# A change to a kernel

A Trainium2 kernel in raw Bass for eight cores. Each change is traced through the code before it is run; then its result is given, and at the end why.

## The inputs

From the reference program:

~~~python
kernel_name = 'mk_cond_resid_d2_seqx_r2_cf0125'
_drawn_inputs = setup_inputs
def setup_inputs(seed: int=0):
    np.random.seed(seed)
    _w = jnp.asarray
    def _rec_inputs():
        import jax
        import jax.numpy as jnp
        _rk = jax.random.key(seed)
        x = -7.109e-05 + 0.9999 * jax.random.normal(jax.random.fold_in(_rk, 1), (128, 128, 1024), jnp.float32)
        _lenS = 128 - jax.random.randint(jax.random.fold_in(_rk, 7), (128,), 0, max(1, 128 // 4) + 1, jnp.int32)
        _lenS2 = 128 - jax.random.randint(jax.random.fold_in(_rk, 8), (128,), 0, max(1, 128 // 4) + 1, jnp.int32)
        itok_B_0_7 = jax.random.randint(jax.random.fold_in(_rk, 11), (128,), 0, 8, jnp.int32)
        itok_B_0_6 = jax.random.randint(jax.random.fold_in(_rk, 12), (128,), 0, 7, jnp.int32)
        return (x, itok_B_0_7, itok_B_0_6)
    x, itok_B_0_7, itok_B_0_6 = _rec_inputs()
    def _L0_cond_setup():
        import jax, jax.numpy as jnp
        import numpy as np
        B, C, D, T, N_SUBJECTS = (128, 128, 128, 1024, 8)
        key = jax.random.key(seed)
        kx, ks, kw = jax.random.split(key, 3)
        x = jax.random.normal(kx, (B, C, T), dtype=jnp.float32)
        subjects = jax.random.randint(ks, (B,), 0, N_SUBJECTS, dtype=jnp.int64)
        weights = jax.random.normal(kw, (N_SUBJECTS, C, D), dtype=jnp.float32) * (1.0 / C ** 0.5)
        return {'x': x, 'subjects': subjects, 'weights': weights}
    _L0_cond_all = _L0_cond_setup()
    _L0_cond_in = {k: v for k, v in _L0_cond_all.items() if k in ('weights',)}
    del _L0_cond_all
    def _L1_cond_setup():
        import jax, jax.numpy as jnp
        import numpy as np
        B, T, D_IN, D_OUT = (16, 1024, 1024, 1024)
        N_ADAPTERS, RANK = (8, 16)
        key = jax.random.key(seed)
        k_x, k_w, k_a, k_b, k_s, k_idx = jax.random.split(key, 6)
        x = jax.random.normal(k_x, (B, T, D_IN), dtype=jnp.float32)
        W = jax.random.normal(k_w, (D_OUT, D_IN), dtype=jnp.float32) * (1.0 / np.sqrt(D_IN))
        A = jax.random.normal(k_a, (N_ADAPTERS, RANK, D_IN), dtype=jnp.float32) * 0.02
        Bm = jax.random.normal(k_b, (N_ADAPTERS, D_OUT, RANK), dtype=jnp.float32) * 0.02
        scalings = jnp.ones((N_ADAPTERS,), dtype=jnp.float32)
        adapter_idx = jax.random.randint(k_idx, (B,), 0, N_ADAPTERS, dtype=jnp.int32)
        return {'x': x, 'W': W, 'A': A, 'Bm': Bm, 'scalings': scalings, 'adapter_idx': adapter_idx}
    _L1_cond_all = _L1_cond_setup()
    _L1_cond_in = {k: v for k, v in _L1_cond_all.items() if k in ('W', 'A', 'Bm', 'scalings')}
    del _L1_cond_all
    return {'x': x, 'itok_B_0_7': itok_B_0_7, 'itok_B_0_6': itok_B_0_6, 'L0_cond_weights': _L0_cond_in['weights'], 'L1_cond_W': _L1_cond_in['W'], 'L1_cond_A': _L1_cond_in['A'], 'L1_cond_Bm': _L1_cond_in['Bm'], 'L1_cond_scalings': _L1_cond_in['scalings']}
def setup_inputs(seed=0):
    import zlib
    import numpy as np
    out = dict(_drawn_inputs(seed))
    spreads = {'L1_cond_scalings': (1.0, 0.2)}
    factors = {}
    for name, (base, spread) in spreads.items():
        noise = np.random.default_rng([zlib.crc32(name.encode()), seed]).standard_normal(out[name].shape)
        drawn = base * np.exp(spread * noise) if base else spread * noise
        out[name] = jnp.asarray(drawn.astype(out[name].dtype))
    for name, factor in factors.items():
        out[name] = (out[name] * factor).astype(out[name].dtype)
    return out
~~~

## The kernel

This version passes the check below. Parts that the changes do not touch are left out, as marked.

~~~python
from contextlib import ExitStack
import concourse.bass as bass
from concourse import mybir
ALU = mybir.AluOpType
ACT = mybir.ActivationFunctionType
F32 = mybir.dt.float32
F32R = mybir.dt.float32r
I32 = mybir.dt.int32
CORES = 8
# ... lines 10 to 16 stand in the diff
BLOCKS_M = ["B11", "B12", "B22", "B21"]
PRODUCTS = ["P1", "P2", "P5", "P4", "P6", "P7", "P3"]
RANKED = 4
# ... lines 20 to 22 left out
FIRST = [("P1", "B11", "b"), ("P2", "B21", "b"), ("P7", "B11", "c"), ("P4", "B21", "c"),
         ("P1", "B12", "a"), ("P2", "B22", "a"), ("P7", "B12", "b"), ("P4", "B22", "b")]
FIRST_LEFTS = ["P1", "P2", "P7", "P4"]
# ... lines 26 to 31 stand in the diff
    PAIRS, _, _, KH, C = x.shape
    HALF = wt.shape[-1]
    D = w0.shape[1]
# ... lines 35 to 50 stand in the diff
        def sb(name, shape, dt=F32, scope=ctx):
            return scope.enter_context(nc.sbuf_tensor(name, shape, dt))
        def sem(name):
# ... lines 54 to 62 stand in the diff
        left_lo = sb("left_lo", [P, LEFT_RING, KH, C], F32R)
        g_raw = sb("g_raw", [P, 2, D])
        g_now = sb("g_now", [P, 2, 2, 2, D], F32R)
        a_raw = sb("a_raw", [P, 2, KT * RANK])
# ... lines 67 to 83 stand in the diff
        ids_landed = sem("ids_landed")
        m_landed = {b: [sem(f"{b}_landed{h}") for h in range(2)] for b in BLOCKS_M}
# ... lines 86 to 106 left out
        z_done = sems("z_done", U_BLOCKS)
# ... lines 108 to 110 left out
        quad_hi_ready = [sem(f"quad_hi_ready{i}") for i in range(2)]
        quad_lo_ready = [sem(f"quad_lo_ready{i}") for i in range(2)]
        first_quad_hi_ready, first_quad_lo_ready = sem("first_quad_hi_ready"), sem("first_quad_lo_ready")
        b_hi_ready = [sem(f"b_hi_ready{s}") for s in range(2)]
        b_lo_ready = [sem(f"b_lo_ready{s}") for s in range(2)]
        r_part_saved, r_summed = sem("r_part_saved"), sem("r_summed")
        r_hi_ready = [sem(f"r_hi_ready{s}") for s in range(2)]
        r_lo_ready = [sem(f"r_lo_ready{s}") for s in range(2)]
        r_mixed = [sem(f"r_mixed{s}") for s in range(2)]
# ... lines 120 to 140 stand in the diff
            return quad_columns(i, i + 1, 2 + i)
        def x_block(name):
            return x_in[:, BLOCKS_X.index(name), :]
# ... lines 144 to 150 left out
        TABLE_OF = {"B11": "P1", "B21": "P2", "B12": "B12", "B22": "P3"}
        def wait_over(eng, name):
            for p in {"B11": ["P5"], "B12": ["P5", "P7"], "B22": ["P5", "P7", "P6"]}[name]:
                eng.wait_ge(table_hi[p], 2)
                eng.wait_ge(table_lo[p], 2)
            eng.wait_ge(t_ready["T4" if name == "B22" else "T2"], 2)
# ... lines 157 to 164 stand in the diff
            return z_out[:, m % Z_RING, :] if m < len(u_seq) - 1 else chain[:, 2, :]
        def wait_left_source(eng, n):
            g, p = seq[n]
            if g == 0:
                eng.wait_ge(x_landed["A21" if p == "P7" else LEFT[p]], 16)
            elif LEFT[p] in BLOCKS_X:
                eng.wait_ge(x_landed[LEFT[p]], 16 * (g + 1))
            else:
                eng.wait_ge(sum_ready[LEFT[p]], g)
        def wait_left_free(eng, n):
            if n >= LEFT_RING:
# ... lines 176 to 178 left out
                else:
                    eng.wait_ge(first_done, len(FIRST) - len(FIRST_LEFTS) + FIRST_LEFTS.index(p) + 1)
        def wait_table_source(eng, p, h):
            if p in TABLE_SUM:
                eng.wait_ge(t_ready[TABLE_SUM[p]], h + 1)
            elif TABLE_SOURCE[p] in m_biased:
                eng.wait_ge(m_biased[TABLE_SOURCE[p]], HK * (h + 1))
# ... lines 186 to 197 stand in the diff
            def load_x(name, g):
                if g:
                    p = {"A11": "P1", "A12": "P2", "A21": "P7", "A22": "P4"}[name]
                    sp.wait_ge(left_hi_ready[p], g)
                    sp.wait_ge(left_lo_ready[p], g)
                    if g > 1:
                        sp.wait_ge(sum_ready[{"A11": "S3", "A12": "S4", "A21": "S3", "A22": "S1"}[name]], g - 1)
                sp.dma_start(x_block(name), x[g, BLOCKS_X.index(name)].rearrange("p k c -> p (k c)")).then_inc(x_landed[name], 16)
# ... lines 206 to 208 left out
            def store_z(name, g):
                m = u_index(name, g)
                sp.wait_ge(z_copied[name], g + 1)
                sp.dma_start(out[2 * g + SAMPLE_OF[name], :, HALF_OF[name] * HALF:(HALF_OF[name] + 1) * HALF],
                             z_place(m)).then_inc(z_stored[m % Z_RING], 16)
# ... lines 214 to 217 left out
            for name in ("B21", "B12", "B22"):
# ... lines 219 to 222 left out
                if name == "B21":
                    load_x("A21", 0)
# ... lines 225 to 247 stand in the diff
        @block.gpsimd
        def _(pool):
            def gather(to, table_ap, which, b, landed, started=None):
# ... lines 251 to 270 left out
            def gather_b(s, g):
                if g:
                    pool.wait_ge(b_hi_ready[s], g)
                    pool.wait_ge(b_lo_ready[s], g)
                gather(b_raw[:, s, :], b_rows, 2, 2 * g + s, b_landed[s])
# ... lines 276 to 349 left out
            make_sum("S3", 1)
            gather_g(1)
# ... lines 352 to 361 stand in the diff
                    make_sum("S2", g + 1)
                    differ_a(g + 1)
# ... lines 364 to 367 left out
        def _(act):
            def split_left(n):
                if n < len(seq):
                    g, p = seq[n]
                    wait_left_source(act, n)
                    wait_left_free(act, n)
                    nc.scalar.copy(left_hi[:, n % LEFT_RING, :, :].rearrange("p k c -> p (k c)"), left_source(p))\
                      .then_inc(left_hi_ready[p], 1)
# ... lines 376 to 381 left out
            def save_p1(g):
# ... lines 383 to 385 left out
                else:
                    wait_over(act, "B12")
                nc.scalar.copy(by_piece(chain[:, 0, :]), acc_data("c")).then_inc(p1_saved, 1)
            def split_u(name, g):
                if g == 0:
                    act.wait_ge(first_done, 2 * FIRST_BLOCKS.index(name) + 2)
                    if name == "C21":
                        act.wait_ge(r_summed, 1)
                    source = acc_data(FIRST_ACCUMULATOR[name] if g == 0 else "c")
                elif name == "C11":
                    act.wait_ge(product_done["P2"], g)
                    source = acc_data("c")
                else:
                    act.wait_ge(c_summed[name], g)
                    source = by_piece(chain[:, {"C21": 0, "C12": 1, "C22": 2}[name], :])
                wait_u_free(act, name, g)
                nc.scalar.copy(by_piece(u_part(name, g, 0)), source).then_inc(u_hi_ready[name], 1)
            def split_piece(c):
                wait_u_free(act, "C12", PAIRS - 1)
                act.wait_ge(c_summed["C12"], PAIRS - 1 + c)
                nc.scalar.copy(by_piece(u_part("C12", PAIRS - 1, 0))[:, c, :], by_piece(chain[:, 1, :])[:, c, :])\
                  .then_inc(u_hi_ready["C12"], 1)
            def split_quads(group, g):
                if g == 1 and group == 0:
                    act.wait_ge(first_done, 4)
                elif g > 1:
                    for p in (("P1", "P2", "P5"), ("P4",))[group]:
                        act.wait_ge(product_done[p], g - 1)
                if group == 0:
# ... lines 415 to 426 stand in the diff
                    act.wait_ge(z_done["C12" if g > 2 else "C22"], g - 1)
                nc.scalar.copy(g_now[:, g % 2, :, 0, :], g_raw[:, :, :]).then_inc(g_hi_ready, 1)
            def split_b(s, g):
# ... lines 430 to 436 stand in the diff
                        act.wait_ge(product_done["P2"], g)
                    else:
                        act.wait_ge(first_done, 2)
                    source = acc_rank("c" if g else "b")
                else:
                    act.wait_ge(r_summed, g + 1)
# ... lines 443 to 449 stand in the diff
                    act.wait_ge(z_done["C12" if s == 0 else "C21" if g > 1 else "C22"], g)
                nc.scalar.copy(stack[:, s, :], r_mix_bank(s, g)).then_inc(stack_hi_ready[s], 1)
            def copy_z(name, g):
                m = u_index(name, g)
                act.wait_ge(z_done[name], g + 1)
                if m == len(u_seq) - 1:
                    act.wait_ge(u_lo_ready["C22"], PAIRS)
                elif m >= Z_RING:
                    act.wait_ge(z_stored[m % Z_RING], 16 * (m // Z_RING))
                else:
                    wait_over(act, "B11")
                nc.scalar.copy(z_place(m), z_bank(m)).then_inc(z_copied[name], 1)
            act.dma_start(ids[:, :], tokens).then_inc(ids_landed, 16)
            def first_pair():
# ... lines 464 to 475 left out
                split_u("C11", 0)
                split_r(0, 0)
# ... lines 478 to 495 stand in the diff
                split_b(1, 0)
# ... lines 497 to 510 stand in the diff
                fill_stack(1, g - 1)
# ... lines 512 to 518 stand in the diff
            def pair(g):
                n = len(FIRST_LEFTS) + len(PRODUCTS) * (g - 1) + AHEAD
                last = g == PAIRS - 1
                if g > 1:
                    pair_start(g)
                else:
# ... lines 525 to 547 stand in the diff
            first_pair()
            for g in range(1, PAIRS):
# ... lines 550 to 556 left out
        def _(dve):
            def split_left(n):
                if n < len(seq):
                    g, p = seq[n]
                    wait_left_source(dve, n)
                    wait_left_free(dve, n)
                    dve.wait_ge(left_hi_ready[p], lefts(p, g))
                    nc.vector.tensor_tensor(left_lo[:, n % LEFT_RING, :, :].rearrange("p k c -> p (k c)"), left_source(p),
                                            left_hi[:, n % LEFT_RING, :, :].rearrange("p k c -> p (k c)"), ALU.subtract)\
                      .then_inc(left_lo_ready[p], 1)
# ... lines 567 to 570 left out
                nc.vector.tensor_tensor(m_block("B11", h), m_block("B12", h), m_block("B11", h), ALU.subtract)\
                  .then_inc(t_ready["T1"], 1)
            def split_table(p, h):
                wait_table_source(dve, p, h)
                dve.wait_ge(table_hi[p], h + 1)
                hi, lo = [t[:, h * HK:(h + 1) * HK, :] for t in table(p)]
                nc.vector.tensor_tensor(lo, m_block(TABLE_SOURCE[p], h), hi, ALU.subtract).then_inc(table_lo[p], 1)
            def sum_chain(name, g):
                to, other, n, p = {"U2": (1, 0, "a", "P6"), "U3": (2, 0, "a", "P7"), "C22": (2, 2, "b", "P5"),
                                   "C21": (0, 0, "a", "P4"), "C12": (1, 1, "b", "P3")}[name]
                dve.wait_ge(product_done[p], g)
                if name in ("U2", "U3"):
                    dve.wait_ge(p1_saved, g)
                    if g > 1:
                        before = {"U2": "C12", "U3": "C22"}[name]
                        dve.wait_ge(u_hi_ready[before], g)
                        dve.wait_ge(u_lo_ready[before], g)
                    else:
                        wait_over(dve, {"U2": "B12", "U3": "B22"}[name])
                else:
                    dve.wait_ge(u2_ready if name == "C12" else u3_ready, g)
                ready = {"U2": u2_ready, "U3": u3_ready}.get(name) or c_summed[name]
                nc.vector.tensor_tensor(by_piece(chain[:, to, :]), acc_data(n), by_piece(chain[:, other, :]), ALU.add)\
                  .then_inc(ready, 1)
            def split_u(name, g):
                wait_u_free(dve, name, g)
                dve.wait_ge(u_hi_ready[name], g + 1)
                if name == "C11":
                    dve.wait_ge(r_hi_ready[0], g + 1)
                if g == 0 or name == "C11":
                    source = acc_data(FIRST_ACCUMULATOR[name] if g == 0 else "c")
                else:
                    source = by_piece(chain[:, {"C21": 0, "C12": 1, "C22": 2}[name], :])
                nc.vector.tensor_tensor(by_piece(u_part(name, g, 1)), source, by_piece(u_part(name, g, 0)), ALU.subtract)\
# ... lines 605 to 625 stand in the diff
                    dve.wait_ge(r_summed, g)
                nc.vector.tensor_copy(r_sum[:, 0, :], acc_rank("b")).then_inc(r_part_saved, 1)
            def sum_r(g):
                if g == 0:
                    dve.wait_ge(first_done, 4)
                    nc.vector.tensor_copy(r_sum[:, 1, :], acc_rank("c")).then_inc(r_summed, 1)
# ... lines 632 to 634 left out
                dve.wait_ge(r_lo_ready[1], g)
                nc.vector.tensor_tensor(r_sum[:, 1, :], acc_rank("a"), r_sum[:, 0, :], ALU.add).then_inc(r_summed, 1)
# ... lines 637 to 649 stand in the diff
            def sum_piece(c):
                dve.wait_ge(u2_ready, PAIRS - 1)
                dve.wait_ge(product_done["P3"], PAIRS - 1 + c)
                nc.vector.tensor_tensor(last_c[:, c, :], acc_data("b")[:, c, :], last_c[:, c, :], ALU.add)\
                  .then_inc(c_summed["C12"], 1)
            def split_piece(c):
                wait_u_free(dve, "C12", PAIRS - 1)
                dve.wait_ge(u_hi_ready["C12"], PAIRS + c)
# ... lines 658 to 664 stand in the diff
            dve.wait_ge(ident_ready, 2)
            def first_pair():
                split_left(0)
# ... lines 668 to 684 left out
                split_table("P3", 0)
                split_table("P3", 1)
# ... lines 687 to 703 stand in the diff
                split_table("P6", 0)
                split_b(1, 0)
                split_table("P6", 1)
# ... lines 707 to 714 stand in the diff
                split_table("P4", 1)
                split_g(1)
            def pair_start(g):
                n = len(FIRST_LEFTS) + len(PRODUCTS) * (g - 1) + AHEAD
                sum_chain("C12", g - 1)
                fill_stack(1, g - 1)
# ... lines 721 to 727 stand in the diff
                last = g == PAIRS - 1
# ... lines 729 to 732 left out
                split_left(n + 2)
# ... lines 734 to 752 stand in the diff
                    split_g(g + 1)
# ... lines 754 to 762 left out
                    split_piece(1)
# ... lines 764 to 770 stand in the diff
        @block.tensor
        def _(pe):
            mm = nc.tensor.matmul
            def multiply_last(to, n, p):
                hi, lo = table(p)
                for b in range(2):
                    for k in range(KH):
# ... lines 778 to 784 stand in the diff
            def multiply(to, n, i, p, ranked_from, starts, made=False, before=None):
                hi, lo = table(p)
                for k in range(KH):
# ... lines 788 to 790 left out
                    if before and k == before[0]:
# ... lines 792 to 802 stand in the diff
                return done
            def first_product(q):
                p, name, n = FIRST[q]
                left, right = FIRST_LEFTS.index(p), TABLE_OF[name]
# ... lines 807 to 813 left out
                if q in (2, 3):
                    pe.wait_ge(first_quad_hi_ready, q - 1)
                    pe.wait_ge(first_quad_lo_ready, q - 1)
                if q == 6:
                    pe.wait_ge(u_lo_ready["C11"], 1)
                    pe.wait_ge(r_lo_ready[0], 1)
                ranked_from = (HK, 0, 0, 0)[q] if q < 4 else KH
                done = multiply(acc[n], left, q % 2, right, ranked_from, q % 2 == 0, made=True,
# ... lines 822 to 829 stand in the diff
                i, n = PRODUCTS.index(p), seq.index((g, p))
                pe.wait_ge(left_hi_ready[p], lefts(p, g))
                pe.wait_ge(left_lo_ready[p], lefts(p, g))
                if i < RANKED:
# ... lines 834 to 846 stand in the diff
                    else:
                        pe.wait_ge(u_lo_ready["C12"], 1)
# ... lines 849 to 865 left out
            def mix_r(s, g):
                pe.wait_ge(r_hi_ready[s], g + 1)
                pe.wait_ge(r_lo_ready[s], g + 1)
                pe.wait_ge(g_lo_ready, g + 1)
# ... lines 870 to 876 stand in the diff
                done.then_inc(r_mixed[s], 1)
            def mix_u(name, g, pieces=1):
# ... lines 879 to 885 stand in the diff
                    before_g, before = u_seq[i - 2]
                    pe.wait_ge(z_copied[before], before_g + 1)
                for c in range(pieces):
                    cols = slice(c * HALF // pieces, (c + 1) * HALF // pieces)
                    pe.wait_ge(u_hi_ready[name], g + 1 + c)
                    pe.wait_ge(u_lo_ready[name], g + 1 + c)
# ... lines 892 to 903 stand in the diff
                    mm(z_ps[:, 0, 0:P], ident[:, :], ident[:, :], start=True, stop=True)
            def first_pair():
# ... lines 906 to 911 left out
                mix_r(1, 0)
# ... lines 913 to 958 stand in the diff
def kernel(x, itok_B_0_7, itok_B_0_6, L0_cond_weights, L1_cond_W, L1_cond_A, L1_cond_Bm, L1_cond_scalings):
    import numpy as np
    import concourse.bacc as bacc
    from concourse.bass_utils import run_bass_kernel_spmd
    x, W, A, Bm = (np.asarray(a) for a in (x, L1_cond_W, L1_cond_A, L1_cond_Bm))
    w0, scalings = np.asarray(L0_cond_weights), np.asarray(L1_cond_scalings)
    subjects, adapters = np.asarray(itok_B_0_7), np.asarray(itok_B_0_6)
    NB, C, T = x.shape
    NA, RANK, _ = A.shape
    O = W.shape[0]
    per, KT = NB // CORES, T // P
    x_t = np.ascontiguousarray(x.reshape(NB // 2, 2, C, 2, KT // 2, P).transpose(0, 1, 3, 5, 4, 2)
# ... lines 971 to 980 stand in the diff
        tokens = np.concatenate([np.tile(subjects[mine], (P, 1)), np.tile(adapters[mine], (P, 1)), partition], axis=1)
        maps.append({"x": x_t[core * per // 2:(core + 1) * per // 2], "tokens": np.ascontiguousarray(tokens),
# ... lines 983 to 989 left out
~~~

## The check

Each version is built for the chip and then run in the instruction-level simulator with its race detector on. The run must end, and the outputs must be finite and agree with the reference within bounds. A version can fail by a data race, a semaphore race, a deadlock, NaN or inf, wrong values, a read of memory that it has not written, or a refusal by the build. The simulator fills memory that was never written with NaN and refuses most reads of bytes that still belong to an earlier tile.

## Change 1, to the kernel above

~~~diff
--- before.py
+++ after.py
@@ -10,7 +10,6 @@
 P = 128
 BANK = 512
 LEFT_RING = 5
-U_RING = 3
 Z_RING = 2
 WARM_UP = 14
 BLOCKS_X = ["A11", "A12", "A21", "A22"]
@@ -26,6 +25,10 @@
 FIRST_ACCUMULATOR = {"C11": "b", "C21": "c", "C12": "a", "C22": "b"}
 FIRST_BLOCKS = ["C11", "C21", "C12", "C22"]
 U_BLOCKS = ["C11", "C22", "C21", "C12"]
+U_HOMES = ["C11", "C12", "C21"]
+MIXED_FIRST = ["C11", "C12", "C21", "C22"]
+MIXED = ["C22", "C21", "C11", "C12"]
+MIXED_LAST = ["C11", "C22", "C21", "C12"]
 SAMPLE_OF = {"C11": 0, "C12": 0, "C21": 1, "C22": 1}
 HALF_OF = {"C11": 1, "C12": 0, "C21": 1, "C22": 0}
 def cond_resid_kernel(nc, x, tokens, w0, wt, a_rows, b_rows, out):
@@ -35,16 +38,16 @@
     NB = 2 * PAIRS
     KT = 2 * KH
     RANK = a_rows.shape[1] // KT
-    QUAD = 2 * RANK
     O = 2 * HALF
     PIECE = HALF // 2
-    COPIES = P // QUAD
-    SPARE = QUAD + PIECE
+    COPIES = P // RANK
+    QUARTER = 2 * RANK
+    SPARE = RANK + PIECE
     AHEAD = LEFT_RING - 1
     HK = KH // 2
-    assert PAIRS > 2 and C == D == P and HALF == BANK and COPIES == 4 and SPARE + P <= BANK and KH == 4
+    assert PAIRS > 2 and C == D == P and HALF == BANK and QUARTER == 32 and SPARE + P <= BANK and KH == 4
     seq = [(g, p) for g in range(PAIRS) for p in (ORDER if g else FIRST_LEFTS)]
-    u_seq = [(g, c) for g in range(PAIRS) for c in (U_BLOCKS if g else FIRST_BLOCKS)]
+    u_seq = [(g, c) for g in range(PAIRS) for c in (MIXED_LAST if g == PAIRS - 1 else MIXED if g else MIXED_FIRST)]
     def lefts(p, g):
         return g + (p in FIRST_LEFTS)
     with ExitStack() as ctx:
@@ -54,9 +57,8 @@
             return ctx.enter_context(nc.semaphore(name))
         def sems(name, keys):
             return {k: sem(f"{name}_{k}") for k in keys}
-        m_quad = sb("m_quad", [P, RANKED, KH, QUAD + HALF], F32R)
-        m_hi = sb("m_hi", [P, len(PRODUCTS) - RANKED, KH, HALF], F32R)
-        m_lo = sb("m_lo", [P, len(PRODUCTS), KH, HALF], F32R)
+        m_quad = sb("m_quad", [P, 2, RANKED, KH, RANK + HALF], F32R)
+        m_plain = sb("m_plain", [P, 2, len(PRODUCTS) - RANKED, KH, HALF], F32R)
         x_in = sb("x_in", [P, len(BLOCKS_X), KH * C])
         s_sum = sb("s_sum", [P, 2, KH * C])
         left_hi = sb("left_hi", [P, LEFT_RING, KH, C], F32R)
@@ -67,17 +69,17 @@
         ident = sb("ident", [P, P])
         ids = sb("ids", [P, 2 * NB + 2], I32)
         rows = sb("rows", [P, 3, NB], I32)
-        r_hi = sb("r_hi", [P, COPIES, QUAD], F32R)
-        r_lo = sb("r_lo", [P, COPIES, QUAD], F32R)
-        r_sum = sb("r_sum", [P, 2, QUAD])
+        r_hi = sb("r_hi", [P, COPIES, RANK], F32R)
+        r_lo = sb("r_lo", [P, COPIES, RANK], F32R)
+        r_sum = sb("r_sum", [P, 2, RANK])
         stack = sb("stack", [P, 2, P], F32R)
-        u_first = sb("u_first", [P, 2, HALF], F32R)
-        b_raw = sb("b_raw", [P, 2, O + 1])
-        b_now = sb("b_now", [P, 2, O], F32R)
+        u_three = sb("u_three", [P, len(U_HOMES), 2, HALF], F32R)
+        b_raw = sb("b_raw", [P, 2, HALF + 2])
+        b_now = sb("b_now", [P, 2, HALF], F32R)
         with ExitStack() as prep:
             m_raw = sb("m_raw", [P, len(BLOCKS_M), KH, HALF], F32, prep)
         z_out = sb("z_out", [P, Z_RING, HALF])
-        u_rest = sb("u_rest", [P, U_RING - 1, 2, HALF], F32R)
+        u_fourth = sb("u_fourth", [P, 2, HALF], F32R)
         chain = sb("chain", [P, 3, HALF])
         acc = {n: ctx.enter_context(nc.psum_tensor(f"acc_{n}", [P, 2, BANK], F32)) for n in "abc"}
         z_ps = ctx.enter_context(nc.psum_tensor("z_ps", [P, 2, BANK], F32))
@@ -120,21 +122,23 @@
         stack_hi_ready = [sem(f"stack_hi_ready{s}") for s in range(2)]
         stack_lo_ready = [sem(f"stack_lo_ready{s}") for s in range(2)]
         def acc_data(n):
-            return acc[n][:, :, QUAD:QUAD + PIECE]
+            return acc[n][:, :, RANK:RANK + PIECE]
         def by_piece(ap):
             return ap.rearrange("p (b c) -> p b c", b=2)
         def acc_rank(n):
-            return acc[n][:, 0, 0:QUAD]
+            return acc[n][:, 0, 0:RANK]
         def r_mix_bank(s, g):
             return acc["ca"[s]][:, 0, SPARE:SPARE + P] if g else z_ps[:, s, 0:P]
         def table(p):
             i = PRODUCTS.index("P4" if p == "B12" else p)
-            hi = m_quad[:, i, :, QUAD:QUAD + HALF] if i < RANKED else m_hi[:, i - RANKED, :, :]
-            return hi, m_lo[:, i, :, :]
+            if i < RANKED:
+                return [m_quad[:, part, i, :, RANK:RANK + HALF] for part in range(2)]
+            return [m_plain[:, part, i - RANKED, :, :] for part in range(2)]
         def quad_columns(first, last, start):
             flat = a_raw[:, :, :].rearrange("p s (k r) -> p (s k) r", r=RANK)
             n = (last - first) * KH
-            return m_quad[:, first:last, :, 0:QUAD].rearrange("p o k r -> p (o k) r"), flat[:, start * KH:start * KH + n, :]
+            hi, lo = [m_quad[:, part, first:last, :, 0:RANK].rearrange("p o k r -> p (o k) r") for part in range(2)]
+            return hi, lo, flat[:, start * KH:start * KH + n, :]
         def quads(group):
             return quad_columns(0, 3, 0) if group == 0 else quad_columns(3, 4, 3)
         def first_quads(i):
@@ -157,8 +161,7 @@
         def u_index(name, g):
             return u_seq.index((g, name))
         def u_part(name, g, part):
-            i = u_index(name, g) % U_RING
-            return u_first[:, part, :] if i == 0 else u_rest[:, i - 1, part, :]
+            return u_three[:, U_HOMES.index(name), part, :] if name in U_HOMES else u_fourth[:, part, :]
         def z_bank(m):
             return z_ps[:, m % 2, :] if m < len(u_seq) - 1 else acc["c"][:, 1, :]
         def z_place(m):
@@ -186,12 +189,10 @@
             else:
                 eng.wait_ge(m_landed[TABLE_SOURCE[p]][h], 16)
         def wait_u_free(eng, name, g):
-            i = u_index(name, g)
-            if i >= U_RING:
-                before_g, before = u_seq[i - U_RING]
-                eng.wait_ge(z_done[before], before_g + 1)
-            elif i:
-                wait_over(eng, ("B11", "B12")[i - 1])
+            if g:
+                eng.wait_ge(z_done[name], g)
+            elif name not in U_HOMES:
+                wait_over(eng, "B11")
         block = ctx.enter_context(nc.Block())
         @block.sync
         def _(sp):
@@ -225,23 +226,26 @@
                     load_x("A22", 0)
             for name in ("A11", "A21", "A22", "A12"):
                 load_x(name, 1)
+            load_x("A11", 2)
             store_z("C11", 0)
-            load_x("A11", 2)
-            store_z("C21", 0)
             store_z("C12", 0)
             load_x("A21", 2)
+            store_z("C21", 0)
+            store_z("C22", 0)
             load_x("A12", 2)
-            store_z("C22", 0)
             load_x("A22", 2)
-            store_z("C11", 1)
             for g in range(2, PAIRS):
+                for name in MIXED[:2]:
+                    store_z(name, g - 1)
                 if g + 1 < PAIRS:
-                    for name in ("A11", "A21", "A12", "A22"):
+                    for name in ("A11", "A21"):
                         load_x(name, g + 1)
-                for name in U_BLOCKS[1:]:
+                for name in MIXED[2:]:
                     store_z(name, g - 1)
-                store_z("C11", g)
-            for name in U_BLOCKS[1:]:
+                if g + 1 < PAIRS:
+                    for name in ("A12", "A22"):
+                        load_x(name, g + 1)
+            for name in MIXED_LAST:
                 store_z(name, PAIRS - 1)
             for i in range(Z_RING):
                 sp.wait_ge(z_stored[i], 16 * (len(U_BLOCKS) * PAIRS // Z_RING))
@@ -352,10 +356,10 @@
             make_sum("S4", 1)
             bias_g(1)
             for g in range(1, PAIRS):
-                gather_b(0, g)
+                gather_b(1, g)
                 if g + 1 < PAIRS:
                     gather_a(g + 1)
-                gather_b(1, g)
+                gather_b(0, g)
                 if g + 1 < PAIRS:
                     gather_g(g + 1)
                     make_sum("S1", g + 1)
@@ -415,12 +419,12 @@
                     act.wait_ge(a_landed, 32 * (g + 1))
                 else:
                     act.wait_ge(a_differed, g)
-                cols, raw = quads(group)
-                nc.scalar.copy(cols[:, :, RANK:QUAD], raw).then_inc(quad_hi_ready[group], 1)
+                hi, _, raw = quads(group)
+                nc.scalar.copy(hi, raw).then_inc(quad_hi_ready[group], 1)
             def split_first_quads(i):
                 act.wait_ge(first_done, i + 1)
-                cols, raw = first_quads(i)
-                nc.scalar.copy(cols[:, :, RANK:QUAD], raw).then_inc(first_quad_hi_ready, 1)
+                hi, _, raw = first_quads(i)
+                nc.scalar.copy(hi, raw).then_inc(first_quad_hi_ready, 1)
             def split_g(g):
                 act.wait_ge(g_biased, g + 1)
                 if g >= 2:
@@ -430,7 +434,8 @@
                 act.wait_ge(b_landed[s], 16 * (g + 1))
                 if g:
                     act.wait_ge(z_done["C12" if s == 0 else "C21" if g > 1 else "C22"], g)
-                nc.scalar.activation(b_now[:, s, :], b_raw[:, s, 0:O], ACT.Copy, scale=b_raw[:, s, O:O + 1]).then_inc(b_hi_ready[s], 1)
+                nc.scalar.activation(b_now[:, s, :], b_raw[:, s, 0:HALF], ACT.Copy, scale=b_raw[:, s, HALF + 1:HALF + 2])\
+                  .then_inc(b_hi_ready[s], 1)
             def split_r(s, g):
                 if s == 0:
                     if g:
@@ -443,7 +448,7 @@
                     source = r_sum[:, 1, :]
                 if g + s:
                     act.wait_ge(r_mixed[1 - s], g + s)
-                nc.scalar.copy(r_hi[:, :, :], source.unsqueeze(1).to_broadcast([P, COPIES, QUAD])).then_inc(r_hi_ready[s], 1)
+                nc.scalar.copy(r_hi[:, :, :], source.unsqueeze(1).to_broadcast([P, COPIES, RANK])).then_inc(r_hi_ready[s], 1)
             def fill_stack(s, g):
                 act.wait_ge(r_mixed[s], g + 1)
                 if g:
@@ -478,18 +483,19 @@
                 split_table("P3")
                 fill_stack(0, 0)
                 split_r(1, 0)
+                split_u("C21", 0)
                 split_table("P5")
                 split_b(0, 0)
                 fill_stack(1, 0)
+                split_u("C12", 0)
                 split_table("P7")
-                split_u("C21", 0)
                 split_left(4)
                 split_quads(0, 1)
                 split_table("P6")
                 split_u("C22", 0)
-                split_u("C12", 0)
+                split_left(5)
                 copy_z("C11", 0)
-                split_left(5)
+                copy_z("C12", 0)
             def second_pair_start():
                 split_left(6)
                 save_p1(1)
@@ -497,14 +503,13 @@
                 split_left(7)
                 split_left(8)
                 split_quads(1, 1)
-                copy_z("C21", 0)
+                split_r(0, 1)
                 split_u("C11", 1)
-                split_r(0, 1)
-                copy_z("C12", 0)
                 split_left(9)
                 split_table("P4")
+                copy_z("C21", 0)
+                copy_z("C22", 0)
                 split_g(1)
-                copy_z("C22", 0)
             def pair_start(g):
                 n = len(FIRST_LEFTS) + len(PRODUCTS) * (g - 1) + AHEAD
                 save_p1(g)
@@ -512,7 +517,6 @@
                 split_u("C12", g - 1)
                 split_left(n)
                 split_left(n + 1)
-                split_u("C11", g)
                 split_r(0, g)
                 copy_z("C22", g - 1)
                 copy_z("C21", g - 1)
@@ -525,23 +529,24 @@
                     second_pair_start()
                 split_left(n + 2)
                 split_left(n + 3)
-                split_b(0, g)
-                if last:
-                    split_b(1, g)
-                if g > 1:
-                    copy_z("C12", g - 1)
+                split_b(1, g)
                 if not last:
                     split_quads(0, g + 1)
                 split_left(n + 4)
+                if g > 1:
+                    copy_z("C11", g - 1)
+                    copy_z("C12", g - 1)
+                    split_u("C11", g)
+                split_b(0, g)
                 fill_stack(0, g)
                 split_u("C22", g)
                 split_left(n + 5)
                 if not last:
                     split_g(g + 1)
-                    split_b(1, g)
+                else:
+                    copy_z("C11", g)
                 split_u("C21", g)
                 split_r(1, g)
-                copy_z("C11", g)
                 split_left(n + 6)
                 if not last:
                     split_quads(1, g + 1)
@@ -605,21 +610,20 @@
                   .then_inc(u_lo_ready[name], 1)
             def split_quads(group, g):
                 dve.wait_ge(quad_hi_ready[group], g + 1 - group)
-                cols, raw = quads(group)
-                nc.vector.tensor_tensor(cols[:, :, 0:RANK], raw, cols[:, :, RANK:QUAD], ALU.subtract).then_inc(quad_lo_ready[group], 1)
+                hi, lo, raw = quads(group)
+                nc.vector.tensor_tensor(lo, raw, hi, ALU.subtract).then_inc(quad_lo_ready[group], 1)
             def split_first_quads(i):
                 dve.wait_ge(first_quad_hi_ready, i + 1)
-                cols, raw = first_quads(i)
-                nc.vector.tensor_tensor(cols[:, :, 0:RANK], raw, cols[:, :, RANK:QUAD], ALU.subtract).then_inc(first_quad_lo_ready, 1)
+                hi, lo, raw = first_quads(i)
+                nc.vector.tensor_tensor(lo, raw, hi, ALU.subtract).then_inc(first_quad_lo_ready, 1)
             def split_g(g):
                 dve.wait_ge(g_hi_ready, g + 1)
                 nc.vector.tensor_tensor(g_now[:, g % 2, :, 1, :], g_raw[:, :, :], g_now[:, g % 2, :, 0, :], ALU.subtract)\
                   .then_inc(g_lo_ready, 1)
             def split_b(s, g):
                 dve.wait_ge(b_hi_ready[s], g + 1)
-                low = b_now[P // 2:P, s, :]
-                nc.vector.scalar_tensor_tensor(low, b_raw[P // 2:P, s, 0:O], b_raw[P // 2:P, s, O:O + 1], low, ALU.mult, ALU.subtract)\
-                  .then_inc(b_lo_ready[s], 1)
+                nc.vector.scalar_tensor_tensor(b_now[:, s, :], b_raw[:, s, 0:HALF], b_raw[:, s, HALF:HALF + 1], b_now[:, s, :],
+                                               ALU.mult, ALU.subtract).then_inc(b_lo_ready[s], 1)
             def save_r_part(g):
                 dve.wait_ge(product_done["P5"], g)
                 if g > 1:
@@ -637,13 +641,13 @@
             def split_r(s, g):
                 dve.wait_ge(r_hi_ready[s], g + 1)
                 source = acc_rank("c" if g else "b") if s == 0 else r_sum[:, 1, :]
-                nc.vector.tensor_tensor(r_lo[:, :, :], source.unsqueeze(1).to_broadcast([P, COPIES, QUAD]), r_hi[:, :, :],
+                nc.vector.tensor_tensor(r_lo[:, :, :], source.unsqueeze(1).to_broadcast([P, COPIES, RANK]), r_hi[:, :, :],
                                         ALU.subtract).then_inc(r_lo_ready[s], 1)
             def fill_stack(s, g):
                 dve.wait_ge(stack_hi_ready[s], g + 1)
-                for q in range(1, COPIES, 2):
-                    part = stack[q * QUAD:(q + 1) * QUAD, s, :]
-                    nc.vector.tensor_tensor(part, r_mix_bank(s, g)[q * QUAD:(q + 1) * QUAD, :], part, ALU.subtract)\
+                for q in range(QUARTER, P, 2 * QUARTER):
+                    part = stack[q:q + QUARTER, s, :]
+                    nc.vector.tensor_tensor(part, r_mix_bank(s, g)[q:q + QUARTER, :], part, ALU.subtract)\
                       .then_inc(stack_lo_ready[s], 1)
             last_c, last_hi, last_lo = [by_piece(t) for t in (
                 chain[:, 1, :], u_part("C12", PAIRS - 1, 0), u_part("C12", PAIRS - 1, 1))]
@@ -658,7 +662,7 @@
                 nc.vector.tensor_tensor(last_lo[:, c, :], last_c[:, c, :], last_hi[:, c, :], ALU.subtract)\
                   .then_inc(u_lo_ready["C12"], 1)
             dve.wait_ge(ids_landed, 16)
-            for i, (token, stride, part) in enumerate(((0, P, 0), (1, P, 0), (1, RANK, 1))):
+            for i, (token, stride, part) in enumerate(((0, P, 0), (1, P, 0), (1, 4 * RANK, 1))):
                 nc.vector.scalar_tensor_tensor(rows[:, i, :], ids[:, token * NB:(token + 1) * NB], stride,
                                                ids[:, 2 * NB + part:2 * NB + part + 1].to_broadcast([P, NB]), ALU.mult, ALU.add)\
                   .then_inc(rows_ready, 1)
@@ -687,17 +691,17 @@
                 sum_r(0)
                 fill_stack(0, 0)
                 split_r(1, 0)
+                split_u("C21", 0)
                 split_table("P5", 0)
                 split_table("P5", 1)
                 split_b(0, 0)
                 fill_stack(1, 0)
+                split_u("C12", 0)
                 split_table("P7", 0)
-                split_u("C21", 0)
                 split_left(4)
                 split_quads(0, 1)
                 split_table("P7", 1)
                 split_u("C22", 0)
-                split_u("C12", 0)
                 split_left(5)
             def second_pair_start():
                 split_left(6)
@@ -707,8 +711,8 @@
                 split_left(7)
                 split_left(8)
                 split_quads(1, 1)
+                split_r(0, 1)
                 split_u("C11", 1)
-                split_r(0, 1)
                 sum_chain("U2", 1)
                 split_left(9)
                 split_table("P4", 0)
@@ -721,7 +725,6 @@
                 split_u("C12", g - 1)
                 split_left(n)
                 split_left(n + 1)
-                split_u("C11", g)
                 split_r(0, g)
             def pair(g):
                 n = len(FIRST_LEFTS) + len(PRODUCTS) * (g - 1) + AHEAD
@@ -734,19 +737,17 @@
                 if g > 1:
                     sum_chain("U2", g)
                 split_left(n + 3)
+                split_b(1, g)
                 save_r_part(g)
+                if not last:
+                    split_quads(0, g + 1)
+                split_left(n + 4)
                 if g > 1:
-                    split_b(0, g)
+                    split_u("C11", g)
+                split_b(0, g)
                 sum_chain("U3", g)
                 sum_chain("C22", g)
-                if g == 1:
-                    split_b(0, g)
-                if not last:
-                    split_quads(0, g + 1)
                 fill_stack(0, g)
-                split_left(n + 4)
-                if last:
-                    split_b(1, g)
                 split_u("C22", g)
                 split_left(n + 5)
                 if not last:
@@ -764,7 +765,6 @@
                 else:
                     split_left(n + 6)
                     split_quads(1, g + 1)
-                    split_b(1, g)
             first_pair()
             for g in range(1, PAIRS):
                 pair(g)
@@ -778,7 +778,7 @@
                         if b and k == KH - 1:
                             mix_r(1, PAIRS - 1)
                         for part, side in ((left_hi, hi), (left_hi, lo), (left_lo, hi)):
-                            done = mm(to[:, b, QUAD:QUAD + PIECE], part[:, n % LEFT_RING, k, :],
+                            done = mm(to[:, b, RANK:RANK + PIECE], part[:, n % LEFT_RING, k, :],
                                       side[:, k, b * PIECE:(b + 1) * PIECE], start=False,
                                       stop=k == KH - 1 and part is left_lo, skip_group_check=True)
                     done.then_inc(product_done[p], 1)
@@ -792,11 +792,10 @@
                         before[1]()
                     for part, side in ((left_hi, hi), (left_hi, lo), (left_lo, hi)):
                         for b in range(2):
-                            if k >= ranked_from and b == 0 and side is hi:
-                                at = slice(0 if part is left_hi else RANK, QUAD + PIECE)
-                                cols, rhs = to[:, 0, at], m_quad[:, i, k, at]
+                            if k >= ranked_from and b == 0:
+                                cols, rhs = to[:, 0, 0:RANK + PIECE], m_quad[:, int(side is lo), i, k, 0:RANK + PIECE]
                             else:
-                                cols, rhs = to[:, b, QUAD:QUAD + PIECE], side[:, k, b * PIECE:(b + 1) * PIECE]
+                                cols, rhs = to[:, b, RANK:RANK + PIECE], side[:, k, b * PIECE:(b + 1) * PIECE]
                             done = mm(cols, part[:, n % LEFT_RING, k, :], rhs,
                                       start=starts and k == 0 and part is left_hi and side is hi,
                                       stop=k == KH - 1 and part is left_lo, skip_group_check=True)
@@ -822,8 +821,8 @@
                                 before=(HK, wait_quads) if q == 0 else None)
                 if q == 0:
                     for k in range(HK):
-                        for part, at in ((left_hi, slice(0, QUAD)), (left_lo, slice(RANK, QUAD))):
-                            done = mm(acc[n][:, 0, at], part[:, left, k, :], m_quad[:, 0, k, at], start=False,
+                        for part, side in ((left_hi, 0), (left_hi, 1), (left_lo, 0)):
+                            done = mm(acc_rank(n), part[:, left, k, :], m_quad[:, side, 0, k, 0:RANK], start=False,
                                       stop=k == HK - 1, skip_group_check=True)
                 done.then_inc(first_done, 1)
             def product(p, g):
@@ -834,13 +833,13 @@
                     pe.wait_ge(quad_hi_ready[i // 3], g + 1 - i // 3)
                     pe.wait_ge(quad_lo_ready[i // 3], g + 1 - i // 3)
                 if p == "P1":
-                    pe.wait_ge(stack_lo_ready[0], COPIES // 2 * g)
+                    pe.wait_ge(stack_lo_ready[0], 2 * g)
                     pe.wait_ge(u_lo_ready["C11" if g > 1 else "C21"], g)
                     pe.wait_ge(r_lo_ready[0] if g > 1 else r_summed, g)
                 if p == "P2":
                     pe.wait_ge(p1_saved, g)
                 if p == "P6":
-                    pe.wait_ge(stack_lo_ready[1], COPIES // 2 * g)
+                    pe.wait_ge(stack_lo_ready[1], 2 * g)
                     pe.wait_ge(r_summed, g)
                     if g > 1:
                         pe.wait_ge(c_summed["C21"], g - 1)
@@ -870,7 +869,7 @@
                 if g:
                     pe.wait_ge(*((u_lo_ready["C11"], g + 1) if s == 0 else (c_summed["C21"], g)))
                 if g:
-                    pe.wait_ge(stack_lo_ready[s], COPIES // 2 * g)
+                    pe.wait_ge(stack_lo_ready[s], 2 * g)
                 for part, half in ((r_hi, 0), (r_hi, 1), (r_lo, 0)):
                     done = mm(r_mix_bank(s, g), part[:, :, :].rearrange("p q r -> p (q r)"), g_now[:, g % 2, s, half, :],
                               start=(g, half) == (0, 0) and part is r_hi, stop=part is r_lo, skip_group_check=True)
@@ -879,7 +878,7 @@
                 s, i = SAMPLE_OF[name], u_index(name, g)
                 pe.wait_ge(g_lo_ready, g + 1)
                 if i < 2:
-                    pe.wait_ge(stack_lo_ready[i], COPIES // 2)
+                    pe.wait_ge(stack_lo_ready[i], 2)
                 elif i == len(u_seq) - 1:
                     pe.wait_ge(u_lo_ready["C11"], PAIRS)
                 else:
@@ -892,12 +891,14 @@
                     for half, part in ((0, 0), (0, 1), (1, 0)):
                         mm(z_bank(i)[:, cols], g_now[:, g % 2, s, half, :], u_part(name, g, part)[:, cols],
                            start=(c, half, part) == (0, 0, 0), stop=False, skip_group_check=True)
-            def add_rank(name, g):
-                s, bank, h = SAMPLE_OF[name], z_bank(u_index(name, g)), HALF_OF[name]
-                pe.wait_ge(stack_lo_ready[s], COPIES // 2 * (g + 1))
-                pe.wait_ge(b_lo_ready[s], g + 1)
-                mm(bank, stack[:, s, :], b_now[:, s, h * HALF:(h + 1) * HALF], start=False, stop=True,
-                   skip_group_check=True).then_inc(z_done[name], 1)
+            def add_rank(names, g):
+                for name in names:
+                    s, bank = SAMPLE_OF[name], z_bank(u_index(name, g))
+                    rows_of = slice(HALF_OF[name] * P // 2, (HALF_OF[name] + 1) * P // 2)
+                    pe.wait_ge(stack_lo_ready[s], 2 * (g + 1))
+                    pe.wait_ge(b_lo_ready[s], g + 1)
+                    mm(bank, stack[rows_of, s, :], b_now[rows_of, s, :], start=False, stop=True,
+                       skip_group_check=True).then_inc(z_done[name], 1)
             def open_clock():
                 pe.wait_ge(ident_ready, 2)
                 for _ in range(WARM_UP):
@@ -913,46 +914,38 @@
                 mix_u("C11", 0)
                 first_product(6)
                 first_product(7)
-                add_rank("C11", 0)
+                mix_u("C12", 0)
+                add_rank(["C11", "C12"], 0)
             def pair(g):
+                last = g == PAIRS - 1
                 product("P1", g)
                 if g > 1:
                     mix_r(1, g - 1)
-                    mix_u("C22", g - 1)
-                else:
-                    mix_u("C21", 0)
-                    mix_u("C12", 0)
                 product("P2", g)
-                if g > 1:
-                    add_rank("C22", g - 1)
-                    mix_u("C21", g - 1)
-                    add_rank("C21", g - 1)
-                else:
-                    add_rank("C21", 0)
-                    add_rank("C12", 0)
+                batch = MIXED[:2] if g > 1 else MIXED_FIRST[2:]
+                for name in batch:
+                    mix_u(name, g - 1)
+                add_rank(batch, g - 1)
                 product("P6", g)
-                if g == 1:
-                    mix_u("C22", 0)
-                    add_rank("C22", 0)
                 product("P5", g)
                 if g > 1:
-                    mix_u("C12", g - 1)
-                    add_rank("C12", g - 1)
+                    for name in MIXED[2:]:
+                        mix_u(name, g - 1)
+                    add_rank(MIXED[2:], g - 1)
                 product("P7", g)
                 mix_r(0, g)
-                mix_u("C11", g)
+                if last:
+                    mix_u("C11", g)
                 product("P4", g)
-                add_rank("C11", g)
-                if g + 1 < PAIRS:
-                    product("P3", g)
-                else:
+                if last:
+                    add_rank(["C11"], g)
                     mix_u("C22", g)
-                    product("P3", g)
+                product("P3", g)
+                if last:
                     mix_u("C21", g)
-                    for name in U_BLOCKS[1:3]:
-                        add_rank(name, g)
+                    add_rank(["C22", "C21"], g)
                     mix_u("C12", g, pieces=2)
-                    add_rank("C12", g)
+                    add_rank(["C12"], g)
             first_pair()
             for g in range(1, PAIRS):
                 pair(g)
@@ -971,10 +964,14 @@
                                .reshape(NB // 2, 4, P, KT // 2, C))
     wt = np.ascontiguousarray(W.reshape(2, O // 2, 2, KT // 2, P).transpose(2, 0, 4, 3, 1)[:, ::-1])
     a_rows = np.ascontiguousarray(A.reshape(NA, RANK, KT, P).transpose(0, 3, 2, 1).reshape(NA * P, KT * RANK))
-    b_rows = np.ascontiguousarray(np.concatenate(
-        [Bm.transpose(0, 2, 1).reshape(NA * RANK, O), np.repeat(scalings, RANK)[:, None]], axis=1))
+    b_rows = np.zeros((NA, 2, 2, RANK, O // 2 + 2), Bm.dtype)
+    b_rows[..., :O // 2] = Bm.reshape(NA, 2, 1, O // 2, RANK).transpose(0, 1, 2, 4, 3)
+    b_rows[..., O // 2] = scalings[:, None, None, None]
+    b_rows[:, :, 1, :, O // 2 + 1] = scalings[:, None, None]
+    b_rows = b_rows.reshape(NA * 4 * RANK, O // 2 + 2)
     w_rows = np.ascontiguousarray(w0.reshape(-1, w0.shape[-1]))
-    partition = np.stack([np.arange(P), np.tile(np.arange(RANK), P // RANK)], axis=1).astype(np.int32)
+    lanes = np.arange(P)
+    partition = np.stack([lanes, lanes // (P // 2) * (2 * RANK) + lanes % (2 * RANK)], axis=1).astype(np.int32)
     maps = []
     for core in range(CORES):
         mine = slice(core * per, (core + 1) * per)
~~~

### Trace

1. The hunks in order:
- Constants: `U_RING` goes; `U_HOMES`, `MIXED_FIRST`, `MIXED`, `MIXED_LAST` arrive.
- Geometry: the rank width falls from 32 to 16 and `COPIES` becomes 8. `u_seq` takes the new orders.
- SBUF: `m_quad`/`m_plain` hold hi and lo parts; `r_*` shrink; `u_three`, `u_fourth`, and half-width `b_raw` and `b_now`.
- Helpers: `table`, `quad_columns`, `u_part`, `wait_u_free`.
- SP: stores and loads are reordered, and A12/A22 loads move behind the C11/C12 stores.
- Pool: `gather_b(1, g)` precedes `gather_b(0, g)`.
- ACT and DVE: quads, `split_b`, `split_r`, `fill_stack`; new places for `split_u`, `copy_z`, `split_b`.
- PE: rank columns on the lo side, `add_rank` on 64 rows, a new mixing order.
- Host: `b_rows` becomes [NA, 2, 2, RANK, 514], with a new lane formula.

2. Space. Tables before: 34816 + 24576 + 57344 = 116736 bytes. After: 67584 + 49152 = 116736. `u_three` adds 8192, `b_raw` gives back 4088, `b_now` 4096, `r_sum` 128. The total shrinks by 120. The overlay under `m_raw` stays below its 32768. Closed.

3. Overlay. `m_raw` gives each block 8192 bytes. `z_out` takes 0–4095 and `u_fourth` 4096–8191, both in B11; `chain` takes 8192–14335, all in B12. `wait_u_free` for C22 at g=0 calls `wait_over(eng, "B11")`, which matches. U3 writes `chain[:, 2, :]`, now in B12, but waits over "B22". That list `["P5", "P7", "P6"]` contains B12's, though it waits for T4 in place of T2. Whether T4 follows T2 depends on lines left out; nothing is concluded from it.

4. Rank arithmetic. For `k >= ranked_from and b == 0`, the lo side reads `m_quad[:, 1, i, k, 0:272]`, so left_hi·lo reaches the same 16 columns. Product 0 starts the bank at k=0 and adds rank columns from k=2; their bits were cleared by the start, so the first write overwrites. The extra loop supplies k=0 and 1 with three combinations. Correct.

5. `b_rows`. A lane maps to `token*64 + lane//64*32 + lane%32`. Part 0 has ACT scale 0, so `b_now` is 0 and DVE writes b·s. Part 1 has ACT write hi, and DVE b·s − hi. Stack rows 32–63 and 96–127 hold lo. Within 64 rows the sum is (hi+lo)·(hi+lo). `rows_of` selects 0–63 for half 0 and 64–127 for half 1, matching both operands' partitions. C11 and C12 go to banks 0 and 1. Closed.

6. First pair. PE runs `mix_u("C12", 0)` after products 6 and 7. ACT's `split_u("C12", 0)` needs `first_done` 6, and DVE follows it. `add_rank(["C11", "C12"], 0)` needs `b_lo_ready[0]` 1 and both u splits; all come earlier on ACT and DVE. In pair 1, `copy_z("C21", 0)` is m=2 and needs `z_stored[0]` 16; SP stores C11 after `load_x("A11", 2)`, which needs only P1's second split and S3's first sum. No cycle here.

7. PSUM reads of `acc["c"]`. ACT now runs `split_r(0, 1)` and then `split_u("C11", 1)`. DVE's `split_r(0, 1)` waits only for `r_hi_ready[0]` and reads `acc_rank("c")`, bank 0, while ACT may be reading the same bank in `split_u`. ACT's `split_u` has no wait on `r_lo_ready[0]`. The old order had DVE wait for both ACT reads: its C11 split, with the wait `dve.wait_ge(r_hi_ready[0], g + 1)`, came before its `split_r`. The Trainium skill's PSUM page says a ScalarE read with a VectorE read on one bank and quadrant does collide. This is an unordered pair on the chip. Whether the simulator reports a pair of reads is not settled by the code.

8. SP against ACT in pair 2. SP's loop at g=2 is `for name in MIXED[:2]: store_z(name, g - 1)` (C22, C21), loads A11 and A21 for g=3, then `for name in MIXED[2:]: store_z(name, g - 1)` (C11, C12), and only then `load_x` of A12 and A22 for g=3. `store_z("C11", 1)` issues `sp.wait_ge(z_copied["C11"], 2)`.
Who raises `z_copied["C11"]` to 2? Only ACT's `copy_z("C11", 1)`, in `pair(2)`. Its place there is after `split_quads(0, 3)` and `split_left(n + 4)`.

9. Does either preceding ACT item need the blocked loads? `split_quads(0, 3)` waits `a_landed` (group 0), and Pool issues `gather_a(3)` before its S1 sum. It does not need them.
`split_left(n + 4)`: n = 4 + 7·1 + 4 = 15, so n+4 = 19. Pair 2 occupies indices 11–17 and pair 3 begins at 18. Index 19 is the second entry of `ORDER` at g=3. `ORDER` is left out; PE's order makes it P2, whose left block is A12 by the map in `load_x`. Then `eng.wait_ge(x_landed["A12"], 16 * 4)` asks for 64. Loads 0, 1 and 2 give 48; the fourth is `load_x("A12", 3)`, behind the C11 store on SP.

10. Could another `ORDER` avoid it? Index 18 (`split_left(n + 3)`) and index 19 both precede the copy. Any product whose left is A12, A22, or a sum built from them needs the blocked loads. P1 alone uses A11 directly, and it can fill only one of the two places. P7 uses S3 in later pairs, as the A21 load's wait on S3 suggests; with the PE order the question does not arise.

11. The cycle: ACT at `split_left(19)` waits for A12 of g=3; SP waits at `store_z("C11", 1)` for `z_copied["C11"]` 2; that needs ACT to pass `split_left(19)`. Both queues are in program order. No other engine raises either semaphore. In pair 1 this did not arise because A12 for g=2 was loaded after stores of g=0, whose copies precede pair 1's later splits. The old loop loaded all four blocks before the C22, C21 and C12 stores, after a C11 store whose copy came in the previous pair.

12. Remaining PE work: P1, P2, the C22/C21 mixing and P6, P5 of pair 2 could finish, but nothing there frees SP or ACT. `add_rank(MIXED[2:], 1)` may complete, yet its copy is never issued.

13. Weighing. The hang in pair 2 is certain on every schedule. The bank overlap of step 7 comes earlier, in pair 1, but depends on timing and on the reporting of paired reads. The forecast is a deadlock between the SP and ACT queues.

Verdict before the run: it deadlocks (chance of passing: 3 in 100).

### Result

The version failed with a data race.

~~~text
PsumBankConflict: PSUM bank conflict (core 0): DVE READ(acc_c) and the earlier Activation READ(acc_c) both use PSUM bank 4, partitions 0-31, and nothing orders them: the earlier instruction is Activation instruction #45 and engine DVE is only synchronized with Activation instructions through #44.
Prior Instruction I-774 : ACT TensorCopy wait:S[z_done_C11]>=1 out=[dt.float32r@u_three_set:[[3072, 128], [1, 512]]] in=[dt.float32@acc_c_set+16:[[1024, 128], [512, 2], [1, 256]]]  update:S[u_hi_ready_C11]++1
Current Instruction I-1424 : DVE TensorTensor wait:S[r_hi_ready0]>=2 out=[dt.float32r@r_lo_set:[[128, 128], [1, 128]]] in=[dt.float32@acc_c_set:[[1024, 128], [0, 8], [1, 16]], dt.float32r@r_hi_set:[[128, 128], [1, 128]]] op=AluOpType.subtract  update:S[r_lo_ready0]++1
~~~

## Trying a fix

Step 7 found it: I-774 is ACT's `split_u("C11", 1)`, I-1424 DVE's `split_r(0, 1)`, both on acc_c's bank 4. ACT must wait for `r_lo_ready[0]` at every g above 0. Steps 8 to 11's queue cycle is mended too, by loading A12 and A22 before the C11 store.

~~~diff
--- before.py
+++ after.py
@@ -239,11 +239,8 @@
                     store_z(name, g - 1)
                 if g + 1 < PAIRS:
-                    for name in ("A11", "A21"):
+                    for name in ("A11", "A21", "A12", "A22"):
                         load_x(name, g + 1)
                 for name in MIXED[2:]:
                     store_z(name, g - 1)
-                if g + 1 < PAIRS:
-                    for name in ("A12", "A22"):
-                        load_x(name, g + 1)
             for name in MIXED_LAST:
                 store_z(name, PAIRS - 1)
@@ -399,4 +396,5 @@
                 elif name == "C11":
                     act.wait_ge(product_done["P2"], g)
+                    act.wait_ge(r_lo_ready[0], g + 1)
                     source = acc_data("c")
                 else:
~~~

DVE's `split_r(0, g)` itself waits only for `r_hi_ready[0]`, which ACT raises before its C11 split, so the new wait for g + 1 likely closes no cycle; DVE's later C11 read follows `u_hi_ready`. The moved loads need splits up to index 16 and the pair 2 sums, none of which likely needs the C11 store. The risk is a further fault in the reordered queues that the first report hid. Chance of passing: 77 in 100.

The patched version passed the check.

The pass bears out the pair of step 7 and shows both hunks sound together, with no chip run. No run tested the load hunk alone, and the hang it targets rests on the left-out `ORDER`. The added wait cures the read conflict and gives up the overlap of ACT's C11 split with DVE's rank read. The load hunk also takes back a part of the change's SP order: the A12 and A22 loads again precede the C12 store, and they now precede the C11 store too, which they followed in the kernel before the change.

## Why change 1 failed

The deciding rule comes from the message and from the Trainium skill's PSUM page: a ScalarE read and a VectorE read of one bank and quadrant collide, even at disjoint columns such as 0–15 and 16–271 here. On a chip, overlapping reads raise an error and mostly return wrong data.

The earlier kernel ran both ACT reads first, and DVE's `split_u` waited for both before DVE reached its own `split_r`.

The trace in hindsight. Step 7 found the exact pair but closed with "Whether the simulator reports a pair of reads is not settled by the code." Step 13 then ranked it below the hang because it "depends on timing and on the reporting of paired reads". Only the physical overlap depends on timing; the missing order is fixed by the semaphores. The PSUM page cited in step 7 includes read against read, and the check runs with a race detector and lists a data race among the ways to fail. Step 13 itself placed the pair in pair 1, before the pair 2 hang.

The cycle of steps 8 to 11 holds on the printed waits if index 19 is P2, as PE's order makes likely. The failing run stopped earlier, so the hang was never run. The patched version lacks that cycle: all four `load_x(name, g + 1)` now precede `store_z("C11", g - 1)`. Step 13 called the hang certain on every schedule although it rests on the left-out `ORDER`. Step 9 left out that `split_quads(0, 3)` also waits on `product_done` of P1, P2 and P5. Step 1 says that `r_*` shrink, but only `r_sum` does: `r_hi` and `r_lo` keep 128 elements per partition, 4 by 32 before and 8 by 16 after.

To carry over. When a change reorders PSUM accesses on one engine, check that every access by another engine to the same bank and quadrant is still ordered against each of them, even where both only read and their columns are disjoint. Rank an unordered pair in an early trip above a hang in a later trip.
